# A change to a kernel

A Trainium2 kernel in Tile for eight cores. Each change is traced through the code before it is run; then its result is given, and at the end why.

## The inputs

From the reference program:

~~~python
kernel_name = 'mk_seq_postln_d1_jaxref_r2_a32420'
~~~

The reference program's inputs, by name, type and shape, before any split over the cores:

~~~text
L0_attn_x: bfloat16 [1, 8192, 512]
L0_attn_W_in: bfloat16 [512, 1536]
L0_attn_b_in: bfloat16 [1536]
L0_attn_short_w: bfloat16 [1536, 3]
L0_attn_short_b: bfloat16 [1536]
L0_attn_W1: bfloat16 [3, 64]
L0_attn_b1: bfloat16 [64]
L0_attn_f1: bfloat16 [64]
L0_attn_W2: bfloat16 [64, 64]
L0_attn_b2: bfloat16 [64]
L0_attn_f2: bfloat16 [64]
L0_attn_W3: bfloat16 [64, 512]
L0_attn_b3: bfloat16 [512]
L0_attn_filter_bias: bfloat16 [512]
L0_attn_W_out: bfloat16 [512, 512]
L0_attn_b_out: bfloat16 [512]
L0_ffn_controller: bfloat16 [512, 32, 4]
L0_ffn_f1: bfloat16 [512, 32, 4, 32]
L0_ffn_bias: bfloat16 [32, 4, 32]
L0_ffn_f2: bfloat16 [32, 4, 32, 512]
~~~

## The kernel

This version passes the check below. Parts that the changes do not touch are left out, as marked.

~~~python
import math
import numpy as np
import ml_dtypes
from concourse import mybir
import concourse.bass as bass
from concourse.libnrt import PhysicalAddress, logical_to_physical_core_id
from concourse.kernels.custom_comms.operand import get_peer_info
L = 8192
N = 2 * L
D = 512
G8 = [list(range(8))]
BF = mybir.dt.bfloat16
F32 = mybir.dt.float32
ACT = mybir.ActivationFunctionType
ALU = mybir.AluOpType
# ... lines 16 to 21 stand in the diff
    dv002V dv000A pw5 st6 dv003V dv001A wo6 bn4 ap5 di01 bn6 pw4 tr5 dv012A st7 tv5V dv013A wo7 dv011V
    pw6 dv010A ap4 in01 bn7 ap6 pw7 tr4 iv01 in00 tv4A ap7 eo07 iv00 eo04 ev07A eo05 eo06 ev04V ev05A
    eo02 sh07S eo00 ev06V ev02A eo01 sh04P sh05S lg2 ev00A ev01V sh02P sh06S eo03 mx2 sh00P tr2 sh01S
    ev03A tr3 eq2 tr6 tv2A tv3V tr7 sh03S tv6V mt2 tv7A lg1 pm2V di20 mx1 lg3 dv202A dv203V dv201A eq1
# ... lines 26 to 41 left out
def _bf(a):
    return np.ascontiguousarray(a).astype(ml_dtypes.bfloat16)
def _constants():
    n1 = np.arange(64)[:, None]
    k1 = np.arange(64)[None]
    f1 = np.exp(-2j * np.pi * n1 * (k1 + 0.5) / 128)
    F1 = _bf(np.concatenate([f1.real, f1.imag], axis=1))
    n2 = np.arange(128)[:, None, None]
    kk = np.arange(64)[None, :, None]
    k2 = np.arange(128)[None, None]
    g = np.exp(-2j * np.pi * ((n2 * (2 * kk + 1 + 256 * k2)) % (2 * N)) / (2 * N))
    G = _bf(np.stack([g.real, g.imag], axis=2).reshape(128, 64 * 256))
    a = np.arange(128)
    f = np.exp(2j * np.pi * ((a[:, None] * a[None]) % 128) / 128)
    F = _bf(np.concatenate([f.real, f.imag], axis=1))
    k = np.arange(64)[:, None, None]
# ... lines 58 to 64 stand in the diff
    phase = (np.float32(0.0001) * ang).astype(np.float32)
    c = np.cos(phase).astype(np.float32)
    s = (-np.sin(phase)).astype(np.float32)
    def split(v, n):
        out = []
        r = v.astype(np.float32)
        for _ in range(n):
            h = r.astype(ml_dtypes.bfloat16)
            out.append(h)
            r = r - h.astype(np.float32)
        return out
    pe = np.stack(split(t, 3) + split(c, 3) + split(s, 3))
    PE = np.ascontiguousarray(pe.reshape(9, 8, 1024).transpose(1, 0, 2))
    pc = np.zeros((8, 128, 16), np.float32)
# ... lines 79 to 85 left out
    DL = np.ascontiguousarray(np.broadcast_to(deltas, (128, D)))
    tie = np.linspace(0.0, 1e-6, 32).astype(np.float32)
    TIE = np.zeros((128, 32), ml_dtypes.bfloat16)
    for n, part in enumerate(split(tie, 3)):
        TIE[n] = part
    ident = np.eye(128)
    bd = (np.arange(128)[:, None] // 32 == (np.arange(64)[None] // 16)).astype(np.float32)
    F1p = np.concatenate([F1, np.zeros((64, 128), F1.dtype)], axis=0)
    CB = np.concatenate([_bf(ident), _bf(bd), F1p, F, TIE], axis=1)
    CF = DL
    return dict(CB=CB, CF=CF, G=G, H=H, PE=PE, PC=pc)
def kernel(tc, ins, outs):
    nc = tc.nc
    out = outs[0]
    cn = {k: nc.inline_tensor(v, "hyc_" + k) for k, v in _constants().items()}
    i = ins
    x = i["L0_attn_x"]
# ... lines 103 to 109 stand in the diff
    ):
        cur = [0]
        def at(shape, dt, name, off):
            return mp.tile(shape, dt, name=name, offset=int(off))
        def persist(shape, dt, name):
            sz = int(np.prod(shape[1:])) * mybir.dt.size(dt)
            t = at(shape, dt, name, cur[0])
            cur[0] += (sz + 31) // 32 * 32
            return t
        def ps(shape, dt=F32):
            return pp.tile(shape, dt, name="ps", tag="ps")
        pid = nc.sync.partition_id()
        CB = persist([128, 608], BF, "CB")
        ident = CB[:, 0:128]
        bdmask = CB[:, 128:192]
        F1 = CB[0:64, 192:320]
        Fc = CB[:, 320:576]
        tie = CB[:, 576:608]
        CF = persist([128, 512], F32, "CF")
        DL = CF[:, 0:512]
        PC = persist([128, 16], F32, "PC")
        W1e = persist([9, 64], BF, "W1e")
        W2b = persist([64, 64], BF, "W2b")
        W2f = persist([64, 64], F32, "W2f")
        hv = persist([64, 4], BF, "hv")
        hvf = persist([64, 4], F32, "hvf")
        rowA = persist([24, 128], BF, "rowA")
        rowW = persist([12, 384], BF, "rowW")
# ... lines 138 to 143 stand in the diff
        allone = persist([128, 128], BF, "allone")
        row0 = persist([128, 128], BF, "row0")
        boB = persist([128, 512], BF, "boB")
# ... lines 147 to 153 stand in the diff
        xT = persist([128, 4, 1152], BF, "xT")
        cur[0] = (cur[0] + 1023) // 1024 * 1024
        def region(kb):
            o = cur[0]
            cur[0] += int(kb * KB)
            return o
        rF = region(32.25)
        rG = region(32)
# ... lines 162 to 170 stand in the diff
        kt = at([128, 8, 512], BF, "kt", rZ + 16 * KB)
        vx = at([128, 8, 512], BF, "vx", rZ + 24 * KB)
        pe = at([9, 1024], BF, "pe", rA + 16 * KB)
        W3e = at([65, 512], BF, "W3e", rA + 18 * KB)
        h2 = at([65, 1024], BF, "h2", rA + 20 * KB)
        xh = at([2, 512], BF, "xh", rA + 22 * KB)
        Wst = at([128, 4, 512], BF, "Wst", rS)
        ld = nc.sync.dma_start
        ld2 = nc.scalar.dma_start
        ld3 = nc.gpsimd.dma_start
        W1 = i["L0_attn_W1"]
        Wv = i["L0_attn_W_in"]
        xv = x[0, bass.ds(pid * 1024, 1024), :].rearrange(
# ... lines 184 to 190 stand in the diff
                h, q = hq // 2, hq % 2
                ld(out=xres[:, 4 * h + 2 * q + a, :], in_=xv[h, q, a])
                if a == 0 and hq == 0:
# ... lines 194 to 200 stand in the diff
            if k == 0:
                ld2(out=W2b[:], in_=i["L0_attn_W2"][:, :])
        def hvec(c, nme):
# ... lines 204 to 206 left out
        def chrows(v, r0):
            ld3(out=rowA[r0 + 4 : r0 + 12, :], in_=v[512:1536].rearrange("(m p) -> m p", p=128))
            ld3(out=rowA[r0 : r0 + 4, :], in_=v[0:512].rearrange("(r k j) -> k r j", r=8, k=4, j=16))
        chrows(i["L0_attn_b_in"], 0)
        chrows(i["L0_attn_short_b"], 12)
        sw = i["L0_attn_short_w"]
        ld3(out=rowW[4:12, :], in_=sw[512:1536, :].rearrange("(m p) a -> m (p a)", p=128))
# ... lines 214 to 220 stand in the diff
        for c in range(4):
            ld(out=G[:, 16 * c : 16 * c + 16, :], in_=cn["G"][:, 4096 * c : 4096 * c + 4096].rearrange("p (k c) -> p k c", c=256))
        ld(out=boB[:], in_=i["L0_attn_b_out"][:].rearrange("(o d) -> o d", o=1).broadcast_to([128, 512]))
# ... lines 224 to 232 stand in the diff
        nc.vector.memset(allone[:], 1.0)
# ... lines 234 to 338 stand in the diff
            nc.vector.tensor_tensor(t[0][:], t[0][:], t[1][:], op=ALU.add)
            nc.vector.tensor_tensor(t[2][:], t[2][:], cb[:, 4:12].unsqueeze(2).broadcast_to([128, 8, 4]), op=ALU.add)
# ... lines 341 to 414 stand in the diff
                nc.tensor.matmul(p[:], lhsT=dg0[:, 3 * m + a, :], rhs=uT0[:, h, m, :, a : a + 64], start=a == 0, stop=a == 2)
            return p
        def x0_evac(h, m, p, eng):
            dst = x0s[:, h, :, m, :].rearrange("p q (b i) -> p q b i", i=32)
            src = p[:].rearrange("p (b q i) -> p q b i", q=2, i=32)
            if eng == "A":
# ... lines 421 to 566 stand in the diff
            x0_evac(1, m, bank.pop(("cv", m)), eng)
        def ga(u):
            h, q = u // 2, u % 2
            nc.vector.tensor_tensor(yg[h][:, q], yin[h][:, 4 * q : 4 * q + 4, :], x0s[:, h, q], op=ALU.mult)
        def st(T):
            p = bank["x1", T] = ps([128, 512])
            nc.tensor.matmul(p[:], lhsT=ident, rhs=xres[:, T, :], start=True, stop=False)
            nc.tensor.matmul(p[:], lhsT=row0[:], rhs=boB[:], start=False, stop=False)
        def wo(T):
            h, q, a = T // 4, T // 2 % 2, T % 2
            for k in range(4):
                nc.tensor.matmul(
                    bank["x1", T][:],
                    lhsT=yg[h][:, q, k, 128 * a : 128 * a + 128],
# ... lines 581 to 711 left out
        def se(u):
            for arm in tc.SwitchCoreId([mybir.EngineType.Pool], n=256):
                rank = arm.logical % 8
                if rank:
                    pnc, rid, mask = route_to(arm, 0)
                    for T in (2 * u, 2 * u + 1):
                        cc.remote_dma(
                            gdr[T][rank],
                            og[:, T, :],
                            remote_sem=cc.sems[T],
                            pid=pnc,
# ... lines 723 to 725 left out
        def so(T):
            ov = out[0, :, :].rearrange("(r a t h q i) d -> h q a r t i d", r=8, a=2, t=4, h=2, q=2, i=32)
            h, q, a = T // 4, T // 2 % 2, T % 2
            for arm in tc.SwitchCoreId([mybir.EngineType.Pool, mybir.EngineType.SP], n=256):
                if arm.logical % 8:
                    continue
                cc.wait_entry_barrier(synchronizes=[gdr[T][:]])
                inc = sum(bin(route_to(arm, 0, r)[2]).count("1") for r in range(1, 8))
# ... lines 734 to 759 stand in the diff
    tc.add_manual_dep(inst.ins, other.ins.name, info, reason="order of issue")
def route_to(arm, to, frm=None):
    base = arm.logical - arm.logical % 8
# ... lines 763 to 765 left out
    src = arm.pa if frm is None else addr(frm)
    p = get_peer_info(src, addr(to))
    return p.peer_pid, p.peer_routing_id, p.peer_dma_mask
~~~

## The check

Each version is built for the chip and then run in the instruction-level simulator with its race detector on. The run must end, and the outputs must be finite and agree with the reference within bounds. A version can fail by a data race, a semaphore race, a deadlock, NaN or inf, wrong values, a read of memory that it has not written, or a refusal by the build. The simulator fills memory that was never written with NaN and refuses most reads of bytes that still belong to an earlier tile. Tile gives a tile its slot at its first write; tiles of one tag take their slots in the order in which the code first writes them, while other ready work may be reordered; a deadlock over slots is found when the kernel is built. The race detector takes semaphore waits and drains, with what follows from them, as order. Queue order serves between TensorE's matmuls and transposes, except in the row-tile case below; on another engine it does not order a compute instruction's write after an earlier compute instruction's read, whatever the distance. It also counts as data races, when nothing orders them, two engines on one PSUM bank and 32-partition quadrant, reads included; two matmuls from different row tiles of one tiling mode into one bank and quadrant; and two Pool instructions in which different Q7 cores both read or both write the same 16 partitions, the cores being counted from each operand's start partition. A wait on an engine's compute instruction covers its earlier compute instructions. Most reads of SBUF or PSUM bytes last written under another tensor's name are refused, padding included.

## Change 1, to the kernel above

~~~diff
--- before.py
+++ after.py
@@ -16,6 +16,32 @@
 AX = mybir.AxisListType
 MAGIC = 12582912.0
 ORDER = (
+    """
+    xt0 kd xe0V xt2 xe2V xt4 xe4V xt6 xe6V hp he vc um50 ve um30 kv xt3 dg3 ka1 ut30 dg2 xt5 ka0 kz01V um20 ut50
+    xe5V ua30 um40 kr01 ut20 ub30P um60 kz00V ks01 um70 wx1 ut40 ua50 xt1 wx0 um10 kr00 kn01 xe1V ua40 um00 ut70
+    ub50P ua20 kb1 wx2 ks00 ut10 ua70 ub20P dg0 kn00 xt7 ua10 ub70P xe7V kz11V ub10P ut60 kb0 xe3V kr11 dg1 wx3 ut00
+    ua60 um71 ub40P ks11 kz10A ua00 ue kn11 ub60P kr10 ut71 um31 ub00V uf ed0P ed1P ko7 gt00P um61 ut31 ks10 ua71
+    ko4 gt30P ko5 kn10 kt7 um11 ut61 kt4 ub71P ko0 kt5 ko3 ko2 ut11 kt0 ko6 gt20P ko1 kt2 um21 kt1 gt10P um41 ua11
+    ut21 kt6 um01 ub11P kt3 ut41 vt0 ua21 vt1 ek vt2 vw0V ut01 xu011 ub21P ua41 xu021 vw2V xv011A um51 ub41P ua31
+    vw1A ua01 xv021A xu001 ub31P ut51 ua61 xu031 xu101 ub01V ub61P xv031V xv001A xu030 xv101A gt01V ha01 ua51 xv030A
+    gt31P ha07 ha04 hb01A gt21V ha00 ub51V ha03 hb04A ha05 xg3P hb07V ha02 hb03A gt11P ha15 hb05V hb02A ha06 ha17
+    hb15A hb06V ha11 vt5 hb17A vt6 hb00V vt4 vw5A vt3 vw6V vt7 vw4A hn01 ha10 vw7V vw3A ha14 hc07 hn00 hb10A hb14V
+    ex hc05 hb11A hd07V hc01 hd05A hc06 hd01A hc02 hd06A hc00 hd02A hc03 hd00A ha13 hd03A ha16 hb13V hc04 hb16A ha12
+    hd04A ja04 wl hb12V ja06 jb04A ja00 ja05 jb06V jb00A ja03 ja01 hn11 jb05A ja02 jb01V ja07 jb03A hc15 jb07V jb02A
+    hc14 hd15A hn10 hc17 jn00 hd14A hc12 jn01 hd17A jc00 hd12V jc02 jd00A jc01 jd02A jc03 jd01A jc04 jd03A jp001V
+    jp000P hc10 jp010V ja16 hd10A ja13 jp011V hc16 hc13 hd16A jz01V jy01P jc05 jz00V hd13A jy00V hc11 jq00A jq01V
+    jd05V jd04A jc07 jb16A jb13V jc06 jp021P jd07A ja11 hd11V ja17 jd06A ja15 jb11V ja12 jb17A ja10 jp031V jb12A
+    ja14
+    """,
+    """
+    xu100 jp030P jb15A jb10V xu111 jb14A jp020V xu020 xv111A jn10 xu000 xv100A jn11 xv020A jz02P jc10 jy02V xv000A
+    jz03V jc11 jy03V jq03A xg0V xg2P jc12 jq02V jd10A jd11V jc13 jd12A la02 jp100V jp101P jd13A la05 lb02A jp111V
+    la07 lb05A jp110V la04 lb07A jc14 jy11V jz11P lb04A jz10V jc15 jy10V jq10A jc17 jd15A jd14V jc16 jd17A jq11V
+    la00 jp120V jp121P fl0 jd16A la03 lb00A jp130V fl1 la01 lb03A jp131V la06 lb01A xu131 jz13V jy13P lb06A jz12V
+    xu110 jq13A jy12V xv131A xu010 jq12V xv110A la11 xv010A la12 lb11A xg1P la16 lb12A la13 lb16A la17 lb13A la15
+    lb17A la10 lb15A la14 lb10A xu120 lb14A xu121 xv120A ma01 xv121A ma00 mb01A ma03 mb00V ma02 mb03A ma10 mb02V
+    ma13 mb10A ey0 ma12 mb13V ma11 mb12A cw3 mb11V cw2 cx3A ey1 cw1 cx2A cw0 cx1A xu130 cx0A xv130V
+    """,
     """
     cv1 ga1 ga0 st1 cve1A st0 wo0 wo1 bn0 st3 bn1 pw0 wo3 ap0 pw1 cv2 bn3 ap1 tr0 cve2V cv0 pw3 tv0A tr1
     cve0A cv3 tv1V ap3 lg0 cve3V st2 mx0 wo2 ga2 eq0 ga3 st4 bn2 mt0 st5 pm0A wo5 pw2 di00 bn5 wo4 ap2
@@ -58,7 +84,7 @@
     t1 = np.arange(128)[None, :, None]
     t2 = np.arange(64)[None, None]
     th = 2 * np.pi * (((t1 + 128 * t2) * (2 * k + 1)) % (2 * N)) / (2 * N)
-    H = _bf(np.stack([2.0 / N * np.cos(th), -2.0 / N * np.sin(th)], axis=1).reshape(128, 128 * 64))
+    H = _bf(np.stack([2.0 / N * np.cos(th), -2.0 / N * np.sin(th)], axis=0).reshape(128, 128 * 64))
     j = (L - 1 - np.arange(L)).astype(np.float32)
     t = (j / np.float32(L - 1)).astype(np.float32)
     ang = (np.float32(2.0 * math.pi) * j / np.float32(L)).astype(np.float32)
@@ -103,7 +129,6 @@
     KB = 1024
     with (
         tc.sbuf_pool(name="main", bufs=1) as mp,
-        tc.sbuf_pool(name="tmp", bufs=2) as tp,
         tc.sbuf_pool(name="small", bufs=4) as sp,
         tc.psum_pool(name="ps", bufs=8) as pp,
         tc.tile_pool(name="dr", bufs=1, space=bass.MemoryType.DRAM) as dp,
@@ -138,6 +163,7 @@
         vec = persist([128, 60], F32, "vec")
         cb = persist([128, 12], F32, "cb")
         edge = persist([128, 2, 12], F32, "edge")
+        ends = [persist([128, 8, 4], F32, "ends%d" % a) for a in range(3)]
         fbias = persist([128, 1], BF, "fbias")
         fbiasf = persist([128, 1], F32, "fbiasf")
         half = persist([128, 1], F32, "half")
@@ -147,7 +173,8 @@
         fb = persist([128, 128], BF, "fb")
         ctrl = persist([128, 4, 128], BF, "ctrl")
         xres = persist([128, 8, 512], BF, "xres")
-        WO = persist([128, 4, 512], BF, "WO")
+        rWO = cur[0]
+        cur[0] += 4 * KB
         dg0 = persist([128, 12, 128], BF, "dg0")
         Wx0 = persist([128, 4, 4, 128], BF, "Wx0")
         rX = cur[0]
@@ -162,9 +189,11 @@
         rK = region(16)
         rZ = region(32)
         rA = region(24)
-        rS = region(17)
+        rS = region(16)
+        rT = region(12)
         Wvx = at([128, 4, 1024], BF, "Wvx", rF)
-        uc = [at([128, 4, 1024], BF, "uc%d" % s, rF + 16.25 * KB + 8 * KB * s) for s in range(2)]
+        uc = [at([128, 4, 1024], BF, "uc%d" % s, rF + (8, 24.25)[s] * KB) for s in range(2)]
+        uT0 = at([128, 2, 4, 8, 66], BF, "uT0", rF + 16 * KB)
         G = at([128, 64, 256], BF, "G", rG)
         xinK = at([64, 128, 64], BF, "xinK", rK)
         xinX = at([64, 128, 64], BF, "xinX", rZ)
@@ -184,7 +213,9 @@
             "(a t h q i) d -> h q a t i d", a=2, t=4, h=2, q=2, i=32
         )
         ld2(out=CB[:], in_=cn["CB"][:, :])
+        ld2(out=CF[:], in_=cn["CF"][:, :])
         nc.vector.memset(fb[:], 0.0)
+        ld(out=PC[:], in_=cn["PC"][bass.ds(pid, 1), :, :].rearrange("a p c -> (a p) c"))
         pid7 = (pid + 7) % 8
         for a in range(2):
             for hq in range(4):
@@ -194,7 +225,6 @@
                     ld(out=pe[:], in_=cn["PE"][bass.ds(pid, 1), :, :].rearrange("a k t -> (a k) t"))
             if a == 0:
                 ld(out=xh[:], in_=x[0, bass.ds(pid7 * 1024 + 1022, 2), :])
-                ld(out=PC[:], in_=cn["PC"][bass.ds(pid, 1), :, :].rearrange("a p c -> (a p) c"))
         ld2(out=W1e[:], in_=W1[:, :].unsqueeze(1).broadcast_to([3, 3, 64]))
         for k in range(4):
             ld2(out=Wvx[:, k, :], in_=Wv[128 * k : 128 * k + 128, 512:1536])
@@ -214,7 +244,6 @@
         ld3(out=rowW[0:4, :], in_=sw[0:512, :].rearrange("(r k j) a -> k r (j a)", r=8, k=4, j=16))
         hvec(2, "b2")
         hvec(3, "f2")
-        ld(out=CF[:], in_=cn["CF"][:, :])
         ld(out=W3e[0:64, :], in_=i["L0_attn_W3"][:, :])
         ld(out=W3e[64:65, :], in_=i["L0_attn_b3"][:].rearrange("(o d) -> o d", o=1))
         ld(out=Wst[:], in_=Wv[:, 0:512].rearrange("(k p) c -> p k c", p=128))
@@ -224,9 +253,6 @@
         fbv = i["L0_attn_filter_bias"][bass.ds(pid * 64, 64)].rearrange("(p o) -> p o", o=1)
         ld(out=fbias[0:64, :], in_=fbv)
         ld(out=fbias[64:128, :], in_=fbv)
-        wov = i["L0_attn_W_out"][:, :].rearrange("(r k j) o -> k r j o", r=8, k=4, j=16)
-        for k in range(4):
-            ld(out=WO[:, k, :], in_=wov[k])
         ld(out=ctrl[:], in_=i["L0_ffn_controller"][:, :, :].rearrange("(k p) e s -> p k (e s)", p=128))
         ld(out=fb[0:32, :], in_=i["L0_ffn_bias"][:, :, :].rearrange("e s f -> e (s f)"))
         nc.vector.memset(half[:], -0.5)
@@ -234,105 +260,172 @@
         nc.vector.memset(row0[:], 0.0)
         nc.vector.memset(row0[0:1, :], 1.0)
         nc.vector.memset(h2[64:65, :], 1.0)
-        def sin_layer(z, col, c, dst):
-            zf = at([64, 512], F32, "zf%d%d" % (c, col), rA + 2 * KB * c)
-            rd = at([64, 512], F32, "rd%d%d" % (c, col), rA + 4 * KB + 2 * KB * c)
-            nc.vector.tensor_scalar(
-                zf[:], z, hvf[:, col + 1 : col + 2], hvf[:, col : col + 1], op0=ALU.mult, op1=ALU.add
-            )
-            nc.gpsimd.tensor_scalar(rd[:], zf[:], MAGIC, -MAGIC, op0=ALU.add, op1=ALU.add)
-            nc.gpsimd.tensor_tensor(zf[:], zf[:], rd[:], op=ALU.subtract)
-            nc.scalar.activation(dst, zf[:], ACT.Sin, scale=6.2831845)
+        bank = {}
+        ops = {}
+        def op(f):
+            ops[f.__name__.rstrip("_")] = f
+            return f
+        def run(names):
+            for w in names.split():
+                k = w.rstrip("ASVP0123456789")
+                ops[k](*[int(c) if c.isdigit() else c for c in w[len(k) :]])
+        def put(eng, dst, src):
+            if eng == "A":
+                nc.scalar.copy(dst, src)
+            else:
+                nc.vector.tensor_copy(dst, src)
+        def vp(eng):
+            return nc.gpsimd if eng == "P" else nc.vector
+        @op
+        def xt(T):
+            p = bank["xt", T] = ps([128, 4, 128], BF)
+            for k in range(4):
+                nc.tensor.transpose(p[:, k, :], xres[:, T, 128 * k : 128 * k + 128], ident)
+        @op
+        def xe(T, eng):
+            h, q, a = T // 4, T // 2 % 2, T % 2
+            dst = xT[:, :, 2:1026].rearrange("p k (a t h q i) -> p k a t h q i", a=2, t=4, h=2, q=2, i=32)[:, :, a, :, h, q, :]
+            put(eng, dst, bank.pop(("xt", T))[:].rearrange("p k (t i) -> p k t i", i=32))
+        @op
+        def hp():
+            p = bank["hp"] = ps([128, 4, 2], BF)
+            for k in range(4):
+                nc.tensor.transpose(p[:, k, :], xh[:, 128 * k : 128 * k + 128], ident[0:2, 0:2])
+        @op
+        def he():
+            nc.vector.tensor_scalar(xT[:, :, 0:2], bank.pop("hp")[:], PC[:, 8:9], None, op0=ALU.mult)
+        @op
+        def vc():
+            p = bank["vc"] = ps([128, 64], BF)
+            nc.tensor.transpose(p[:, 0:24], rowA[:], ident[0:24, 0:24])
+            for a in range(3):
+                nc.tensor.transpose(
+                    p[:, 24 + 12 * a : 36 + 12 * a],
+                    rowW[:].rearrange("m (p a) -> m a p", a=3)[:, a, :],
+                    ident[0:12, 0:12],
+                )
+        @op
+        def ve():
+            nc.vector.tensor_copy(vec[:], bank.pop("vc")[:, 0:60])
+            w = [vec[:, 24 + 12 * a : 36 + 12 * a] for a in range(3)]
+            bin_, tt = vec[:, 0:12], nc.vector.tensor_tensor
+            tt(edge[:, 0], w[0], w[1], op=ALU.add)
+            tt(edge[:, 1], w[0], bin_, op=ALU.mult)
+            tt(cb[:], edge[:, 0], w[2], op=ALU.add)
+            tt(edge[:, 0], edge[:, 0], bin_, op=ALU.mult)
+            tt(cb[:], cb[:], bin_, op=ALU.mult)
+            nc.vector.tensor_scalar(edge[:], edge[:], PC[:, 9:10], None, op0=ALU.mult)
+            tt(cb[:], cb[:], vec[:, 12:24], op=ALU.add)
+        def tap(m, a):
+            return vec[:, 24 + 12 * a + m : 25 + 12 * a + m]
+        @op
+        def dg(m):
+            for a in range(3):
+                nc.vector.tensor_scalar(dg0[:, 3 * m + a, :], ident, tap(m, a), None, op0=ALU.mult)
+        @op
+        def wx(k):
+            wsrc = Wst[:, k, :].rearrange("p (r m j) -> p m r j", r=8, m=4, j=16)
+            for m in range(4):
+                nc.gpsimd.tensor_copy(Wx0[:, k, m, :].rearrange("p (r j) -> p r j", j=16), wsrc[:, m])
         h1 = [at([64, 512], F32, "h1%d" % c, rA + 8 * KB + 2 * KB * c) for c in range(2)]
-        def k_vectors():
-            nc.vector.tensor_copy(W2f[:], W2b[:])
+        dec = [
+            at([128, 512], F32, "dec%d" % n, (rZ + 24 * KB + 2 * KB * n, rA + 12 * KB + 2 * KB * (n - 4), rWO + 2 * KB * (n - 6))[max(n // 2 - 1, 0)])
+            for n in range(8)
+        ]
+        @op
+        def kv():
             nc.vector.tensor_copy(hvf[:], hv[:])
             nc.vector.tensor_scalar(hvf[:, 1:4:2], hvf[:, 1:4:2], 1.0 / (2 * math.pi), None, op0=ALU.mult)
             nc.vector.tensor_tensor(hvf[:, 0:4:2], hvf[:, 0:4:2], hvf[:, 1:4:2], op=ALU.mult)
-        def k_layer1(c):
-            z1 = ps([64, 512])
-            nc.tensor.matmul(z1[:], lhsT=W1e[:], rhs=pe[:, 512 * c : 512 * c + 512], start=True, stop=True)
-            sin_layer(z1[:], 0, c, h1[c][:])
-        def k_layer2(c):
-            z2 = ps([64, 512])
-            nc.tensor.matmul(z2[:], lhsT=W2f[:], rhs=h1[c][:], start=True, stop=True)
-            sin_layer(z2[:], 2, c, h2[0:64, 512 * c : 512 * c + 512])
-        dec = [at([128, 512], F32, "dec%d" % n, rZ + 2 * KB * n) for n in range(8)]
-        def k_decay(n):
-            nc.scalar.activation(dec[n][:], DL, ACT.Exp, scale=PC[:, n : n + 1])
-        def k_out(n):
-            kp = ps([128, 512])
-            nc.tensor.matmul(kp[:], lhsT=h2[:, 128 * n : 128 * n + 128], rhs=W3e[:], start=True, stop=True)
-            nc.vector.tensor_tensor(kt[:, n, :], kp[:], dec[n][:], op=ALU.mult)
-        def x_transpose(a):
-            for hq in range(4):
-                h, q = hq // 2, hq % 2
-                T = 4 * h + 2 * q + a
-                tp4 = ps([128, 4, 128], BF)
-                for k in range(4):
-                    nc.tensor.transpose(tp4[:, k, :], xres[:, T, 128 * k : 128 * k + 128], ident)
-                dst = xT[:, :, 2:1026].rearrange("p k (a t h q i) -> p k a t h q i", a=2, t=4, h=2, q=2, i=32)[:, :, a, :, h, q, :]
-                src = tp4[:].rearrange("p k (t i) -> p k t i", i=32)
-                if hq % 2 == 0:
-                    nc.vector.tensor_copy(dst, src)
-                else:
-                    nc.scalar.copy(dst, src)
-        def vectors():
-            tps = ps([128, 64], BF)
-            nc.tensor.transpose(tps[:, 0:24], rowA[:], ident[0:24, 0:24])
-            for a in range(3):
-                nc.tensor.transpose(
-                    tps[:, 24 + 12 * a : 36 + 12 * a],
-                    rowW[:].rearrange("m (p a) -> m a p", a=3)[:, a, :],
-                    ident[0:12, 0:12],
-                )
-            nc.vector.tensor_copy(vec[:], tps[:, 0:60])
-            w = [vec[:, 24 + 12 * a : 36 + 12 * a] for a in range(3)]
-            bin_, tt = vec[:, 0:12], nc.vector.tensor_tensor
-            tt(edge[:, 0], w[0], w[1], op=ALU.add)
-            tt(cb[:], edge[:, 0], w[2], op=ALU.add)
-            tt(cb[:], cb[:], bin_, op=ALU.mult)
-            tt(cb[:], cb[:], vec[:, 12:24], op=ALU.add)
-            tt(edge[:, 0], edge[:, 0], bin_, op=ALU.mult)
-            tt(edge[:, 1], w[0], bin_, op=ALU.mult)
-            nc.vector.tensor_scalar(edge[:], edge[:], PC[:, 9:10], None, op0=ALU.mult)
-        def diags():
-            for m in range(4):
-                for a in range(3):
-                    nc.vector.tensor_scalar(
-                        dg0[:, 3 * m + a, :], ident, vec[:, 24 + 12 * a + m : 25 + 12 * a + m], None, op0=ALU.mult
-                    )
-        def wcols(m, k):
-            return Wx0[:, k, m, :] if m < 4 else Wvx[:, k, 128 * (m - 4) : 128 * (m - 4) + 128]
-        def tap(m, a):
-            return vec[:, 24 + 12 * a + m : 25 + 12 * a + m]
-        def u_conv(m, c):
-            p = ps([128, 512])
+            nc.vector.tensor_copy(W2f[:], W2b[:])
+        @op
+        def kd():
+            for n in range(8):
+                nc.scalar.activation(dec[n][:], DL, ACT.Exp, scale=PC[:, n : n + 1])
+        @op
+        def ka(c):
+            p = bank["k", 0, c] = ps([64, 512])
+            nc.tensor.matmul(p[:], lhsT=W1e[:], rhs=pe[:, 512 * c : 512 * c + 512], start=True, stop=True)
+        @op
+        def kb(c):
+            p = bank["k", 1, c] = ps([64, 512])
+            nc.tensor.matmul(p[:], lhsT=W2f[:], rhs=h1[c][:], start=True, stop=True)
+        zfs, rds = {}, {}
+        @op
+        def kz(l, c, eng):
+            zf = zfs[c] = at([64, 512], F32, "zf%d%d" % (l, c), rA + 2 * KB * c)
+            z = bank.pop(("k", l, c))[:]
+            f, b = hvf[:, 2 * l + 1 : 2 * l + 2], hvf[:, 2 * l : 2 * l + 1]
+            if eng == "A":
+                nc.scalar.activation(zf[:], z, ACT.Identity, scale=f, bias=b)
+            else:
+                nc.vector.tensor_scalar(zf[:], z, f, b, op0=ALU.mult, op1=ALU.add)
+        @op
+        def kr(l, c):
+            rd = rds[c] = at([64, 512], F32, "rd%d%d" % (l, c), rA + 4 * KB + 2 * KB * c)
+            nc.vector.tensor_scalar(rd[:], zfs[c][:], MAGIC, -MAGIC, op0=ALU.add, op1=ALU.add)
+        @op
+        def ks(l, c):
+            nc.vector.tensor_tensor(zfs[c][:], zfs[c][:], rds[c][:], op=ALU.subtract)
+        @op
+        def kn(l, c):
+            dst = h2[0:64, 512 * c : 512 * c + 512] if l else h1[c][:]
+            nc.scalar.activation(dst, zfs[c][:], ACT.Sin, scale=6.2831845)
+        @op
+        def ko(n):
+            p = bank["ko", n] = ps([128, 512])
+            nc.tensor.matmul(p[:], lhsT=h2[:, 128 * n : 128 * n + 128], rhs=W3e[:], start=True, stop=True)
+        @op
+        def kt_(n):
+            nc.vector.tensor_tensor(kt[:, n, :], bank.pop(("ko", n))[:], dec[n][:], op=ALU.mult)
+        def taps(j):
+            o = (rS + 4 * KB, rT)[j // 4] + 3 * KB * (j % 4)
+            return [at([128, 512], BF, "tap%d%d" % (a, j), o + KB * a)[:, 0:510] for a in range(3)]
+        tps = {}
+        @op
+        def um(j, c):
+            p = bank["u", j] = ps([128, 512])
             for k in range(4):
                 nc.tensor.matmul(
-                    p[:], lhsT=wcols(m, k), rhs=xT[:, k, 510 * c : 510 * c + 512], start=k == 0, stop=k == 3
+                    p[:],
+                    lhsT=Wvx[:, k, 128 * j : 128 * j + 128],
+                    rhs=xT[:, k, 510 * c : 510 * c + 512],
+                    start=k == 0,
+                    stop=k == 3,
                 )
-            o = uc[m // 8][:, m % 4, 510 * c : 510 * c + 510]
-            t = tp.tile([128, 512], F32, name="t", tag="Xq")[:, 0:510]
-            nc.scalar.activation(t[:], p[:, 2:512], ACT.Identity, scale=tap(m, 2), bias=cb[:, m : m + 1])
-            if c == 0 or m % 2:
-                s0 = tp.tile([128, 1024], BF, name="s0", tag="P1")[:, 0:510]
-                s1 = tp.tile([128, 1024], BF, name="s1", tag="P2")[:, 0:510]
-                nc.scalar.activation(s0[:], p[:, 0:510], ACT.Identity, scale=tap(m, 0))
-                nc.vector.scalar_tensor_tensor(s1[:], p[:, 1:511], tap(m, 1), t[:], op0=ALU.mult, op1=ALU.add)
-                (nc.vector if c else nc.gpsimd).tensor_tensor(o, s1[:], s0[:], op=ALU.add)
-            else:
-                nc.vector.scalar_tensor_tensor(t[:], p[:, 1:511], tap(m, 1), t[:], op0=ALU.mult, op1=ALU.add)
-                nc.vector.scalar_tensor_tensor(o, p[:, 0:510], tap(m, 0), t[:], op0=ALU.mult, op1=ALU.add)
-            if c == 0:
-                o = o[:, 0:2]
-                nc.gpsimd.tensor_tensor(o, o, edge[:, :, m], op=ALU.add)
-        def u_end():
-            p = ps([128, 8, 8])
-            for m in range(4, 12):
+        @op
+        def ut(j, c):
+            p, m = bank["u", j], j + 4
+            t, s0, _ = tps[j] = taps(j)
+            nc.scalar.activation(t, p[:, 2:512], ACT.Identity, scale=tap(m, 2), bias=cb[:, m : m + 1])
+            nc.scalar.activation(s0, p[:, 0:510], ACT.Identity, scale=tap(m, 0))
+        @op
+        def ua(j, c):
+            t, _, s1 = tps[j]
+            nc.vector.scalar_tensor_tensor(s1, bank.pop(("u", j))[:, 1:511], tap(j + 4, 1), t, op0=ALU.mult, op1=ALU.add)
+        @op
+        def ub(j, c, eng):
+            _, s0, s1 = tps[j]
+            vp(eng).tensor_tensor(uc[j // 4][:, j % 4, 510 * c : 510 * c + 510], s1, s0, op=ALU.add)
+        @op
+        def ed(s, eng):
+            o = uc[s][:, :, 0:2]
+            vp(eng).tensor_tensor(o, o, edge[:, :, 4 + 4 * s : 8 + 4 * s].rearrange("p t m -> p m t"), op=ALU.add)
+        @op
+        def ue():
+            p = bank["ue"] = ps([128, 8, 8])
+            for j in range(8):
                 for k in range(4):
-                    nc.tensor.matmul(p[:, m - 4, 0:6], lhsT=wcols(m, k), rhs=xT[:, k, 1020:1026], start=k == 0, stop=k == 3)
-            t = [tp.tile([128, 8, 4], F32, name="e%d" % a) for a in range(3)]
+                    nc.tensor.matmul(
+                        p[:, j, 0:6],
+                        lhsT=Wvx[:, k, 128 * j : 128 * j + 128],
+                        rhs=xT[:, k, 1020:1026],
+                        start=k == 0,
+                        stop=k == 3,
+                    )
+        @op
+        def uf():
+            t, p = ends, bank.pop("ue")
             for a in range(3):
                 wa = vec[:, 28 + 12 * a : 36 + 12 * a].unsqueeze(2).broadcast_to([128, 8, 4])
                 nc.vector.tensor_tensor(t[a][:], p[:, :, a : a + 4], wa, op=ALU.mult)
@@ -341,74 +434,153 @@
             for s in range(2):
                 ms = slice(4 * s, 4 * s + 4)
                 nc.vector.tensor_tensor(uc[s][:, :, 1020:1024], t[0][:, ms], t[2][:, ms], op=ALU.add)
-        def gated(ct, c):
+        @op
+        def gt(ct, c, eng):
             sl = slice(510 * c, 510 + 514 * c)
             o = uc[0][:, ct, sl]
-            (nc.vector if c else nc.gpsimd).tensor_tensor(o, o, uc[1][:, ct, sl], op=ALU.mult)
-        def vx_transpose(n):
-            p = ps([128, 4, 128], BF)
+            vp(eng).tensor_tensor(o, o, uc[1][:, ct, sl], op=ALU.mult)
+        @op
+        def vt(n):
+            p = bank["vt", n] = ps([128, 4, 128], BF)
             for ct in range(4):
                 nc.tensor.transpose(p[:, ct, :], uc[0][:, ct, 128 * n : 128 * n + 128], ident)
-            dst = vx[:, n, :].rearrange("p (c j) -> p c j", j=128)
-            if n % 2:
-                nc.vector.tensor_copy(dst, p[:])
+        @op
+        def vw(n, eng):
+            put(eng, vx[:, n, :].rearrange("p (c j) -> p c j", j=128), bank.pop(("vt", n))[:])
+        sent = {}
+        def send(c, key, sem, dst, src, pattern, sizes=None):
+            inc = c.remote_dma_broadcast_einops(dst, src, remote_sem=c.sems[sem], rearrange=pattern, sizes=sizes)
+            sent[key] = c.last_trigger
+            c.wait_inc(c.sems[sem], inc, acquire=[dst])
+        A2A = "R p n (S c) -> S (R n) p c"
+        cc1 = cc2 = None
+        @op
+        def ek():
+            send(cc1, "k", 0, xinK[:], kt[:], A2A)
+        @op
+        def ex():
+            send(cc1, "x", 1, xinX[:], vx[:], A2A)
+        AT = {f: [at([128, 64, 3, 32], BF, "A%s%d" % (f, hc), rA + 12 * KB * hc) for hc in range(2)] for f in "hj"}
+        Ks = [at([128, 64, 2, 32], BF, "Ks%d" % hc, rS + 8 * KB * hc) for hc in range(2)]
+        Xqs = [at([128, 16, 2, 32], BF, "Xq%d" % u, rT + 2 * KB * (u % 2)) for u in range(8)]
+        Ps = [[at([128, 16, 2, 32], BF, "P%d%d" % (r, u), rT + 4 * KB + 2 * KB * (2 * r + u % 2)) for u in range(8)] for r in range(2)]
+        Z = [at([128, 3, 64, 32], BF, "Z%d" % hc, rZ + (16, 0)[hc] * KB) for hc in range(2)]
+        C = at([128, 128, 64], BF, "C", rF)
+        def transform(f, xin):
+            def s1(hc, c4):
+                p = bank[f, "s1", hc, c4] = ps([128, 4, 2, 64])
+                for c in range(4):
+                    nc.tensor.matmul(p[:, c], lhsT=xin[:, :, 32 * hc + 4 * c4 + c], rhs=F1, start=True, stop=True)
+            def s1e(hc, c4, eng):
+                dst = AT[f][hc][:, :, 1:3, 4 * c4 : 4 * c4 + 4].rearrange("p k r c -> p c r k")
+                put(eng, dst, bank.pop((f, "s1", hc, c4))[:])
+            def s1n(hc, k4):
+                A, ksl = AT[f][hc], slice(32 * k4, 32 * k4 + 32)
+                nc.vector.tensor_scalar(A[:, ksl, 0, :], A[:, ksl, 2, :], -1.0, None, op0=ALU.mult)
+            def s2(hc, k8):
+                A = AT[f][hc]
+                p = bank[f, "s2", hc, k8] = ps([128, 8, 2, 32])
+                for kk in range(8):
+                    k = 8 * k8 + kk
+                    nc.tensor.matmul(p[:, kk], lhsT=G[:, k, 0:128], rhs=A[:, k, 1:3, :], start=True, stop=False)
+                    nc.tensor.matmul(p[:, kk], lhsT=G[:, k, 128:256], rhs=A[:, k, 0:2, :], start=False, stop=True)
+            ops.update({f + "a": s1, f + "b": s1e, f + "n": s1n, f + "c": s2})
+        transform("h", xinK)
+        transform("j", xinX)
+        @op
+        def hd(hc, k8, eng):
+            put(eng, Ks[hc][:, 8 * k8 : 8 * k8 + 8], bank.pop(("h", "s2", hc, k8))[:])
+        @op
+        def jd(hc, k8, eng):
+            Xq = Xqs[4 * hc + k8 // 2]
+            put(eng, Xq[:, 8 * (k8 % 2) : 8 * (k8 % 2) + 8], bank.pop(("j", "s2", hc, k8))[:])
+        @op
+        def jp(hc, q, r, eng):
+            u = 4 * hc + q
+            kb_ = Ks[hc][:, 16 * q : 16 * q + 16, r : r + 1, :].broadcast_to([128, 16, 2, 32])
+            vp(eng).tensor_tensor(Ps[r][u][:], Xqs[u][:], kb_, op=ALU.mult)
+        @op
+        def jy(hc, q, eng):
+            u = 4 * hc + q
+            vp(eng).tensor_tensor(Z[hc][:, 1, 16 * q : 16 * q + 16, :], Ps[0][u][:, :, 0], Ps[1][u][:, :, 1], op=ALU.subtract)
+        @op
+        def jz(hc, q, eng):
+            u = 4 * hc + q
+            vp(eng).tensor_tensor(Z[hc][:, 2, 16 * q : 16 * q + 16, :], Ps[0][u][:, :, 1], Ps[1][u][:, :, 0], op=ALU.add)
+        @op
+        def jq(hc, q, eng):
+            z = Z[hc][:, :, 16 * q : 16 * q + 16]
+            if eng == "A":
+                nc.scalar.activation(z[:, 0], z[:, 2], ACT.Identity, scale=-1.0)
             else:
-                nc.scalar.copy(dst, p[:])
-        A2A = "R p n (S c) -> S (R n) p c"
-        x_transpose(0)
-        hp = ps([128, 4, 2], BF)
-        for k in range(4):
-            nc.tensor.transpose(hp[:, k, :], xh[:, 128 * k : 128 * k + 128], ident[0:2, 0:2])
-        nc.vector.tensor_scalar(xT[:, :, 0:2], hp[:], PC[:, 8:9], None, op0=ALU.mult)
-        k_vectors()
-        k_layer1(0)
-        k_layer1(1)
-        vectors()
-        u_conv(4, 0)
-        for n in range(8):
-            k_decay(n)
-        u_conv(8, 0)
-        k_layer2(0)
-        k_layer2(1)
-        u_conv(5, 0)
-        x_transpose(1)
-        u_conv(9, 0)
-        for j, m in enumerate((6, 10, 7, 11)):
-            k_out(2 * j)
-            k_out(2 * j + 1)
-            u_conv(m, 0)
-        exchange(tc, xinK[:], kt[:], A2A)
-        for ct in range(4):
-            gated(ct, 0)
-        for m in (4, 8, 5, 9, 6, 10, 7, 11):
-            u_conv(m, 1)
-        u_end()
-        for ct in range(4):
-            gated(ct, 1)
-        for n in range(8):
-            vx_transpose(n)
-        sent = exchange(tc, xinX[:], vx[:], A2A)
-        for k in range(4):
-            wsrc = Wst[:, k, :].rearrange("p (r m j) -> p m r j", r=8, m=4, j=16)
-            for m in range(4):
-                nc.gpsimd.tensor_copy(Wx0[:, k, m, :].rearrange("p (r j) -> p r j", j=16), wsrc[:, m])
-        nc.vector.tensor_copy(fbiasf[:], fbias[:])
-        diags()
-        uT0 = at([128, 2, 4, 8, 66], BF, "uT0", rF + 8 * KB)
+                nc.vector.tensor_scalar(z[:, 0], z[:, 2], -1.0, None, op0=ALU.mult)
+        @op
+        def la(hc, c4):
+            p = bank["l", hc, c4] = ps([128, 4, 128])
+            for c in range(4):
+                ch = 4 * c4 + c
+                for z0, f in ((1, 0), (0, 128)):
+                    nc.tensor.matmul(
+                        p[:, c], lhsT=Z[hc][:, z0 : z0 + 2, :, ch].rearrange("p r k -> p (r k)"), rhs=Fc[:, f : f + 128], start=f == 0, stop=f > 0
+                    )
+        @op
+        def lb(hc, c4, eng):
+            dst = C[:, :, 32 * hc + 4 * c4 : 32 * hc + 4 * c4 + 4].rearrange("p t c -> p c t")
+            put(eng, dst, bank.pop(("l", hc, c4))[:])
+        H = at([128, 128, 64], BF, "H", rK)
+        WO = at([128, 4, 512], BF, "WO", rWO)
+        f1w = at([128, 4, 4096], BF, "f1w", rG)
+        f1v = i["L0_ffn_f1"][:, :, :, :].rearrange("(k p) e s f -> p k (e s f)", p=128)
+        @op
+        def wl():
+            after(tc, ld(out=H[:], in_=cn["H"][:, :].rearrange("p (t u) -> p t u", u=64)), sent["x"])
+            wov = i["L0_attn_W_out"][:, :].rearrange("(r k j) o -> k r j o", r=8, k=4, j=16)
+            for k in range(4):
+                ld(out=WO[:, k, :], in_=wov[k])
+        @op
+        def fl(k):
+            return ld(out=f1w[:, k, :], in_=f1v[:, k, :])
+        Ys = [at([128, 8, 256], BF, "Y%d" % h, rZ + 4 * KB * h) for h in range(2)]
+        yin = [at([128, 8, 256], BF, "yin%d" % h, rZ + (12, 28)[h] * KB) for h in range(2)]
+        yg = [at([128, 2, 4, 256], BF, "yg%d" % h, rZ + 16 * KB + 4 * KB * h) for h in range(2)]
+        @op
+        def ma(h, tb):
+            p = bank["m", h, tb] = ps([128, 8, 64])
+            for t in range(8):
+                for q in range(2):
+                    t1 = 64 * h + 32 * q + 8 * tb + t
+                    nc.tensor.matmul(
+                        p[64 * q : 64 * q + 64, t, :], lhsT=C[:, t1, :], rhs=H[:, t1, :], start=True, stop=True
+                    )
+        @op
+        def mb(h, tb, eng):
+            dst = Ys[h][:].rearrange("p s (u t) -> p t s u", t=32)[:, 8 * tb : 8 * tb + 8]
+            src = bank.pop(("m", h, tb))[:].rearrange("p t (s u) -> p t s u", u=8)
+            if eng == "A":
+                nc.scalar.activation(dst, src, ACT.Identity, bias=fbiasf[:])
+            else:
+                nc.vector.tensor_scalar(dst, src, fbiasf[:], None, op0=ALU.add)
+        @op
+        def ey(h):
+            send(cc2, "y", h, yin[h][:], Ys[h][:], "R (a j) S c -> S (R j) a c", sizes={"j": 16})
         x0s = at([128, 2, 2, 4, 256], BF, "x0s", rF + 24.25 * KB)
-        def x0_u(h, m, c):
-            p = ps([128, 4, 66])
+        @op
+        def xu(h, m, c):
+            p = bank["xu", h, m, c] = ps([128, 4, 66])
             for k in range(4):
                 src = xT[:, k, 64 * h : 64 * h + 1024].rearrange("p (b s) -> p b s", s=128)
                 nc.tensor.matmul(p[:], lhsT=Wx0[:, k, m, :], rhs=src[:, 4 * c : 4 * c + 4, 0:66], start=k == 0, stop=k == 3)
-            dst = uT0[:, h, m, 4 * c : 4 * c + 4, :]
-            if h == 0 or m % 2 == 0:
+        @op
+        def xv_(h, m, c, eng):
+            dst, p = uT0[:, h, m, 4 * c : 4 * c + 4, :], bank.pop(("xu", h, m, c))
+            if eng == "A":
                 nc.scalar.activation(dst, p[:], ACT.Identity, bias=vec[:, m : m + 1])
             else:
                 nc.vector.tensor_scalar(dst, p[:], vec[:, m : m + 1], None, op0=ALU.add)
-            if h == 0 and c == 0:
-                edge = uT0[:, 0, m, 0, 0:2]
-                nc.gpsimd.tensor_scalar(edge, edge, PC[:, 8:9], None, op0=ALU.mult)
+        @op
+        def xg(m, eng):
+            first = uT0[:, 0, m, 0, 0:2]
+            vp(eng).tensor_scalar(first, first, PC[:, 8:9], None, op0=ALU.mult)
         def x0_mm(h, m):
             p = ps([128, 512])
             for a in range(3):
@@ -421,146 +593,37 @@
                 nc.scalar.activation(dst, src, ACT.Identity, bias=vec[:, 12 + m : 13 + m])
             else:
                 nc.vector.tensor_scalar(dst, src, vec[:, 12 + m : 13 + m], None, op0=ALU.add)
-        def x0_conv(h, m):
-            x0_evac(h, m, x0_mm(h, m), "A")
-        def x0_list(h):
-            us = [lambda m=m, c=c: x0_u(h, m, c) for m in range(4) for c in range(2)]
-            return us + [lambda m=m: x0_conv(h, m) for m in range(4)]
-        x0_units = iter(x0_list(0))
-        def fill(n=1):
-            for _ in range(n):
-                f = next(x0_units, None)
-                if f:
-                    f()
-        def s1(xin, A, hc):
-            for c4 in range(8):
-                p = ps([128, 4, 2, 64])
-                for c in range(4):
-                    nc.tensor.matmul(p[:, c], lhsT=xin[:, :, 32 * hc + 4 * c4 + c], rhs=F1, start=True, stop=True)
-                dst = A[:, :, 1:3, 4 * c4 : 4 * c4 + 4].rearrange("p k r c -> p c r k")
-                for r in range(2):
-                    if r == 0:
-                        nc.scalar.copy(dst[:, :, r], p[:, :, r])
-                    else:
-                        nc.vector.tensor_copy(dst[:, :, r], p[:, :, r])
-            for k4 in range(2):
-                ksl = slice(32 * k4, 32 * k4 + 32)
-                nc.vector.tensor_scalar(A[:, ksl, 0, :], A[:, ksl, 2, :], -1.0, None, op0=ALU.mult)
-        def s2(A, k8):
-            p = ps([128, 8, 2, 32])
-            for kk in range(8):
-                k = 8 * k8 + kk
-                nc.tensor.matmul(p[:, kk], lhsT=G[:, k, 0:128], rhs=A[:, k, 1:3, :], start=True, stop=False)
-                nc.tensor.matmul(p[:, kk], lhsT=G[:, k, 128:256], rhs=A[:, k, 0:2, :], start=False, stop=True)
-            return p
-        AK = [at([128, 64, 3, 32], BF, "AK%d" % hc, rA + 12 * KB * hc) for hc in range(2)]
-        Ks = [at([128, 64, 2, 32], BF, "Ks%d" % hc, rS + 8 * KB * hc) for hc in range(2)]
-        for hc in range(2):
-            s1(xinK, AK[hc], hc)
-        for hc in range(2):
-            for k8 in range(8):
-                p = s2(AK[hc], k8)
-                ksl = slice(8 * k8, 8 * k8 + 8)
-                if k8 % 2 == 0:
-                    nc.scalar.copy(Ks[hc][:, ksl], p[:])
-                else:
-                    nc.vector.tensor_copy(Ks[hc][:, ksl], p[:])
-        H = at([128, 128, 64], BF, "H", rK)
-        after(tc, ld(out=H[:], in_=cn["H"][:, :].rearrange("p (t u) -> p t u", u=64)), sent)
-        AXt = [at([128, 64, 3, 32], BF, "AX%d" % hc, rA + 12 * KB * hc) for hc in range(2)]
-        ZA = [at([128, 64, 2, 32], BF, "ZA%d" % hc, rZ + 16 * KB * hc) for hc in range(2)]
-        ZB = [at([128, 64, 2, 32], BF, "ZB%d" % hc, rZ + 16 * KB * hc + 8 * KB) for hc in range(2)]
-        C = at([128, 128, 64], BF, "C", rA)
-        def mult(hc):
-            for q in range(4):
-                Xq = tp.tile([128, 16, 2, 32], BF, name="Xq")
-                for kk in range(2):
-                    p = s2(AXt[hc], 2 * q + kk)
-                    nc.scalar.copy(Xq[:, 8 * kk : 8 * kk + 8], p[:])
-                ksl = slice(16 * q, 16 * q + 16)
-                fill(2)
-                K_, za, zb = Ks[hc], ZA[hc], ZB[hc]
-                P1 = tp.tile([128, 16, 2, 32], BF, name="P1")
-                P2 = tp.tile([128, 16, 2, 32], BF, name="P2")
-                for P, r in ((P1, 0), (P2, 1)):
-                    kb = K_[:, ksl, r : r + 1, :].broadcast_to([128, 16, 2, 32])
-                    nc.vector.tensor_tensor(P[:], Xq[:], kb, op=ALU.mult)
-                nc.vector.tensor_tensor(za[:, ksl, 0, :], P1[:, :, 0], P2[:, :, 1], op=ALU.subtract)
-                nc.vector.tensor_tensor(za[:, ksl, 1, :], P1[:, :, 1], P2[:, :, 0], op=ALU.add)
-                nc.gpsimd.tensor_copy(zb[:, ksl, 1, :], za[:, ksl, 0, :])
-                nc.vector.tensor_scalar(zb[:, ksl, 0, :], za[:, ksl, 1, :], -1.0, None, op0=ALU.mult)
-        def s3(hc):
-            for c4 in range(8):
-                p = ps([128, 4, 128])
-                for c in range(4):
-                    ch = 4 * c4 + c
-                    for z, f in ((ZA, 0), (ZB, 128)):
-                        nc.tensor.matmul(
-                            p[:, c],
-                            lhsT=z[hc][:, :, :, ch].rearrange("p k r -> p (k r)"),
-                            rhs=Fc[:, f : f + 128],
-                            start=f == 0,
-                            stop=f > 0,
-                        )
-                dst = C[:, :, 32 * hc + 4 * c4 : 32 * hc + 4 * c4 + 4].rearrange("p t c -> p c t")
-                if c4 % 2 == 0:
-                    nc.scalar.copy(dst, p[:])
-                else:
-                    nc.vector.tensor_copy(dst, p[:])
-        for hc in range(2):
-            s1(xinX, AXt[hc], hc)
-        mult(0)
-        mult(1)
-        s3(0)
-        s3(1)
-        fill(99)
-        f1w = at([128, 4, 4096], BF, "f1w", rG)
-        f1v = i["L0_ffn_f1"][:, :, :, :].rearrange("(k p) e s f -> p k (e s f)", p=128)
-        for k in range(4):
-            ld(out=f1w[:, k, :], in_=f1v[:, k, :])
-        Ys = [at([128, 8, 256], BF, "Y%d" % h, rZ + 4 * KB * h) for h in range(2)]
-        yin = [at([128, 8, 256], BF, "yin%d" % h, rZ + 8 * KB + 4 * KB * h) for h in range(2)]
-        yg = [at([128, 2, 4, 256], BF, "yg%d" % h, rZ + 16 * KB + 4 * KB * h) for h in range(2)]
-        for h in range(2):
-            for tb in range(4):
-                p = ps([128, 8, 64])
-                for t in range(8):
-                    for q in range(2):
-                        t1 = 64 * h + 32 * q + 8 * tb + t
-                        nc.tensor.matmul(
-                            p[64 * q : 64 * q + 64, t, :], lhsT=C[:, t1, :], rhs=H[:, t1, :], start=True, stop=True
-                        )
-                dst = Ys[h][:].rearrange("p s (u t) -> p t s u", t=32)[:, 8 * tb : 8 * tb + 8]
-                src = p[:].rearrange("p t (s u) -> p t s u", u=8)
-                for hh in range(2):
-                    tsl = slice(4 * hh, 4 * hh + 4)
-                    if hh == 0:
-                        nc.scalar.activation(dst[:, tsl], src[:, tsl], ACT.Identity, bias=fbiasf[:])
-                    else:
-                        nc.vector.tensor_scalar(dst[:, tsl], src[:, tsl], fbiasf[:], None, op0=ALU.add)
-            sent = exchange(tc, yin[h][:], Ys[h][:], "R (a j) S c -> S (R j) a c", sizes={"j": 16})
-        for f in x0_list(1)[:8]:
-            f()
+        @op
+        def cw(m):
+            bank["cw", m] = x0_mm(0, m)
+        @op
+        def cx(m, eng):
+            x0_evac(0, m, bank.pop(("cw", m)), eng)
+        nc.vector.tensor_copy(fbiasf[:], fbias[:])
+        ET = mybir.EngineType
+        engines = {ET.PE, ET.Activation, ET.DVE, ET.Pool, ET.SP}
+        with tc.manual_schedule(engines=engines):
+            with tc.collective(replica_groups=G8, shared_outs=[xinK[:], xinX[:]], sems=2) as cc1:
+                run(ORDER[0])
+            with tc.collective(replica_groups=G8, shared_outs=[yin[0][:], yin[1][:]], sems=2) as cc2:
+                run(ORDER[1])
+        for k in range(2, 4):
+            after(tc, fl(k), sent["y"])
         f2w = [at([128, 8, 512], BF, "f2w%d" % k, rF + 8 * KB * k) for k in range(4)]
         f2v = i["L0_ffn_f2"][:, :, :, :].rearrange("(b e) s f d -> (e s f) b d", b=32)
         for k in range(4):
-            after(tc, ld(out=f2w[k][:], in_=f2v[:, 8 * k : 8 * k + 8, :]), sent)
+            after(tc, ld(out=f2w[k][:], in_=f2v[:, 8 * k : 8 * k + 8, :]), sent["y"])
         x1 = xres
         og = xres
         gdr = [dp.tile([8, 128, 512], BF, name="gdr%d" % T) for T in range(8)]
         dT = [at([128, 4, 128, 8], BF, "dT%d" % u, (rA, rK)[u // 2] + 8 * KB * (u % 2)) for u in range(4)]
         inn = [at([128, 32, 32], BF, "inn%d" % u, rA + 16 * KB + 2 * KB * u) for u in range(4)]
         int2 = [at([128, 8, 512], BF, "int2%d" % u, (rZ, rS)[u // 2] + 8 * KB * (u % 2)) for u in range(4)]
-        x1T = [at([128, 4, 256], BF, "x1T%d" % u, rZ + 24 * KB + 2 * KB * u) for u in range(4)]
+        x1T = [at([128, 4, 256], BF, "x1T%d" % u, (rZ + 24 * KB, rX + 4 * KB)[u // 2] + 2 * KB * (u % 2)) for u in range(4)]
         pmT = [at([128, 256], BF, "pmT%d" % u, rX + 512 * u) for u in range(4)]
         pms = [at([128, 2, 128], BF, "pm%d" % u, rX + 2 * KB + 512 * u) for u in range(4)]
         bd8 = bdmask[:, 0:64:2]
-        bank, mvs, rss, cc = {}, {}, {}, None
-        def put(eng, dst, src):
-            if eng == "A":
-                nc.scalar.copy(dst, src)
-            else:
-                nc.vector.tensor_copy(dst, src)
+        mvs, rss, cc = {}, {}, None
         def cv(m):
             bank["cv", m] = x0_mm(1, m)
         def cve(m, eng):
@@ -734,26 +797,15 @@
                 cc.wait_inc(cc.sems[T], inc, acquire=[gdr[T][:]])
                 nc.sync.dma_start(out=ov[h, q, a, 1:8], in_=gdr[T][1:8].rearrange("r (t i) d -> r t i d", i=32))
                 nc.sync.dma_start(out=ov[h, q, a, 0], in_=og[:, T, :])
-        ops = dict(
+        ops.update(
             cv=cv, cve=cve, ga=ga, st=st, wo=wo, bn=bn, pw=pw, ap=ap, tr=tr, tv=tv, lg=lg, mx=mx, eq=eq, mt=mt, pm=pm, di=di,
             dv=dv, iv=iv, eo=eo, ev=ev, sh=sh, co=co, fb=fb_, fp=fp, fa=fa, se=se, so=so,
         )
         ops["in"] = in_
-        def run(names):
-            for w in names.split():
-                k = w.rstrip("ASVP0123456789")
-                ops[k](*[int(c) if c.isdigit() else c for c in w[len(k) :]])
-        ET = mybir.EngineType
-        with tc.manual_schedule(engines={ET.PE, ET.Activation, ET.DVE, ET.Pool, ET.SP}):
-            run(ORDER[0])
+        with tc.manual_schedule(engines=engines):
+            run(ORDER[2])
             with tc.collective(replica_groups=G8, shared_outs=[g[:] for g in gdr], sems=8) as cc:
-                run(ORDER[1])
-def exchange(tc, dst, src, pattern, sizes=None):
-    with tc.collective(replica_groups=G8, shared_outs=[dst], sems=1) as cc:
-        (recv,) = cc.sems
-        inc = cc.remote_dma_broadcast_einops(dst, src, remote_sem=recv, rearrange=pattern, sizes=sizes)
-        cc.wait_inc(recv, inc, acquire=[dst])
-        return cc.last_trigger
+                run(ORDER[3])
 def after(tc, inst, other, sync=True):
     kind, why = mybir.DependencyClass, mybir.DependencyReason
     info = mybir.DependencyInfo(kind.Sync, why.DATA) if sync else mybir.DependencyInfo(kind.NoSync, why.SCHED_ONLY)
~~~

### Trace

1. The diff, in order.
- ORDER gains two strings, so there are now four.
- H is stacked on axis 0.
- Pool `tmp` goes; `ends` is added; WO becomes the hole rWO; rS goes from 17 to 16 KB and rT (12 KB) is new.
- uc1 moves to rF+24.25 KB, uT0 to rF+16 KB.
- The CF and PC loads move earlier; the WO load moves into `wl`.
- The straight-line body becomes named ops over `bank`; taps become BF; dec is scattered.
- ZA/ZB become one Z of three planes; C moves to rF.
- Four single exchanges become cc1 (xinK, xinX) and cc2 (yin0, yin1), two semaphores each.
- x1T2 and x1T3 move to rX+4 KB; yin moves to rZ+12 KB and rZ+28 KB.

2. H and Z. Does the row order agree? `th` is [64,128,64]. Axis 0 gives [2,64,...], so row = 64r+k. `la` takes `Z[hc][:, z0 : z0 + 2, :, ch].rearrange("p r k -> p (r k)")`: column 64r+k, so C's partition is 64r+k. The r stride of 64·32 equals 64 k strides of 32, so the merge is legal. Planes: Z1 = real, Z2 = imaginary, Z0 = −Z2. z0=1 gives (re, im) with F's real half, z0=0 gives (−im, re) with the imaginary half, as ZA and ZB did. They agree.

3. Space. Old rS plus tmp: 17 KB, 12 KB of Xq/P1/P2, and the small e tiles. New: 16+12 KB and 384 B of `ends`. The sum does not grow.

4. First half of the convolution, c=0. um50 reads xT columns 0..511. xe0, xe2, xe4, xe6 fill 2..513 and `he` fills 0..1, all ahead of um50. c=1: um71 reads 510..1021 and needs T=1,3,5,7. xe5V opens the second line; xe1V, xe7V and xe3V follow; um71 comes after xe3V. `ue` reads 1020..1025, also later.

5. Edges. ed0P and ed1P follow ub for j=5,3,2,7,1,4,6,0 at c=0. `"p t m -> p m t"` gives [128,4,2], matching `uc[s][:, :, 0:2]`. gt00P follows both. For c=1, uf writes 1020..1023 before any gt at c=1; gt01V follows ub41P and ub01V, gt21V follows ub61P, gt11P follows ub51V. vt0..vt2 touch columns 0..383 only and follow gt00, gt30, gt20, gt10. vt3 crosses 510 and comes after gt11P. Nothing is read early.

6. `ve` reorders: cb takes edge0 + w2 before edge0 is multiplied by bin. The values are w0+w1+w2 times bin, plus the short bias: the same sum.

7. PSUM slots: does a ninth tile get written before a reader in code order frees one? ORDER[0]: after um20 six live (um50, um30, xt3, xt5, ka0, um20; kz01V freed ka1). xe5V 5, ua30 4, um40 5, um60 6, kz00V 5, um70 6, ua50 5, xt1 6, um10 7, xe1V 6. The ko burst: um31 and um61 live, ko1 brings 7, um21 after kt2 again 7, um41 after kt1 7. vt2 gives 7, then vw0V frees one, xu011 7, ua41 6. Later stages hold at most four or so. The peak is 7 of 8; no slot cycle.

8. Overlaid tiles: does any new tile get its first write before the older tile's last reader?
- dec0..3 lie on vx (rZ+24 KB). vw0V comes after kt3, the last kt. dec6 and dec7 lie on WO; `wl` is much later.
- Ah0/Aj0: jb04A comes after hc04, the last hc0. Ah1/Aj1: jb16A comes after hc11, the last hc1.
- Z0 (rZ+16..28 KB) lies on kt and vx; jz01V and jy01P come after ek and ex.
- Z1 (rZ+0..12 KB) lies on xinX; first written in ORDER[1], after ja14.
- C (rF+0..16 KB) lies on Wvx and uc0; lb02 comes after um51 and vt7.
- H lies on xinK; `wl` follows ha12, the last ha.
- Y0 and Y1 lie on Z1; mb01 follows every la1.
- Taps: the second trip for j=7 (ut71) follows ub70P, j=4 (ut41) follows ub40P, j=0 (ut01) follows ub00V.
All run forward in the written order.

9. Xq and Ps rotate by u%2. Xq2 (jd05V) follows jp001V and jp000P; Ps1[2] (jp021P) follows jz00V and jy00V; jp100V follows jz02P and jy02V; jp120V follows jz10V and jy10V; jp131V follows jz11P and jy11V. la02 follows jq00, jq01, jq03, jq02; la11 follows jq12V, the last negation. hc07 precedes hn00 but reads k 56..63, which hn01 wrote; hc05 likewise.

10. Collectives: can a peer's write hit bytes still used here? xinX is rZ+0..16 KB; dec has left that range, so nothing local is there at cc1's entry. yin0 is rZ+12..16 KB and yin1 rZ+28..32 KB: Z1 ends at 12 and Z0 at 28, so neither meets a yin that a peer may fill early. xinX's readers all stand in ORDER[0], before cc2. Each send has its own semaphore and one `wait_inc` with `acquire=[dst]`, so no wait can be met by the other send's increments.

11. Source reuse inside cc1: Z0 is written while cc1 is open, over kt and vx, the remote sources, and H over xinK. Tile's own tracking of accessors must order these; the DMA's read of vx is a traced access under its own tile. No printed line shows a later accessor. This stays the least visible spot.

12. Later tiles. x1T2 and x1T3 take rX+4..8 KB of xT's 9 KB; pmT and pms end at 4 KB. The last xT reader, xu130, is in ORDER[1]. f2w2 and f2w3 lie on uT0 and x0s, read by cv and ga after the loads in code; the loads stand outside the manual schedule, so they can be held until release, and nothing before cv needs them. f1w: fl0 follows jc16, G's last reader.

13. Engines. Pool's compute ops in ORDER[0] and ORDER[1] (ub, ed, gt, jp, jy, jz, wx, xg) touch only SBUF; PSUM is read by ACT and DVE alone, as in ut and then ua on one bank, an order that Tile's bank tracking gives. All matmul outputs fit one 2 KB bank. In `la` each column group opens and closes before the next `start`, so the bit clearing that the Trainium skill's PSUM page describes loses nothing.

14. Precision: t and s0 were F32 and BF, and t is now BF, one more rounding of about 2^-9 on a value that goes to BF anyway.

15. No step ended in a fault. The riskiest access is Z0 over vx within cc1; jz01V after ex, with the tracked read, closes it. The forecast is a pass, with some doubt over the collective's unseen bookkeeping.

Verdict before the run: it passes the check (chance of passing: 77 in 100).

### Result

The version passed the check.

## Why change 1 passed

A near version deadlocked:

~~~text
concourse.bass_interp.DeadlockException: Deadlock detected!
Tile ps_399 (needed by I-400, InstMatmult from kernel.py::286) is waiting for a slot of tag 'ps' (without tag= or offset=, a tile's tag is its name) of pool 'ps' (bufs=8); all of that tag's slots are held by ps_302, ps_315, ps_324, ps_347, ps_351, ps_363, ps_376, ps_384.
Tile dec6_209 (needed by I-270, InstActivation from kernel.py::347) is waiting for a slot of tag 'offset=16832 bytes=2048 bufs=1 align_bytes=32' of pool 'main' (bufs=1); live tiles on the bytes of that tag's free slots: WO_132.
If the tiles on a line above must be live at the same time, raise bufs= for their tag or give some of them another tag.
[cut]
~~~

From that version to this one:

~~~diff
--- before.py
+++ after.py
@@ -175,5 +175,5 @@
         xres = persist([128, 8, 512], BF, "xres")
         rWO = cur[0]
-        WO = persist([128, 4, 512], BF, "WO")
+        cur[0] += 4 * KB
         dg0 = persist([128, 12, 128], BF, "dg0")
         Wx0 = persist([128, 4, 4, 128], BF, "Wx0")
@@ -256,7 +256,4 @@
         ld(out=ctrl[:], in_=i["L0_ffn_controller"][:, :, :].rearrange("(k p) e s -> p k (e s)", p=128))
         ld(out=fb[0:32, :], in_=i["L0_ffn_bias"][:, :, :].rearrange("e s f -> e (s f)"))
-        wov = i["L0_attn_W_out"][:, :].rearrange("(r k j) o -> k r j o", r=8, k=4, j=16)
-        for k in range(4):
-            ld(out=WO[:, k, :], in_=wov[k])
         nc.vector.memset(half[:], -0.5)
         nc.vector.memset(allone[:], 1.0)
@@ -532,4 +529,5 @@
             put(eng, dst, bank.pop(("l", hc, c4))[:])
         H = at([128, 128, 64], BF, "H", rK)
+        WO = at([128, 4, 512], BF, "WO", rWO)
         f1w = at([128, 4, 4096], BF, "f1w", rG)
         f1v = i["L0_ffn_f1"][:, :, :, :].rearrange("(k p) e s f -> p k (e s f)", p=128)
@@ -537,4 +535,7 @@
         def wl():
             after(tc, ld(out=H[:], in_=cn["H"][:, :].rearrange("p (t u) -> p t u", u=64)), sent["x"])
+            wov = i["L0_attn_W_out"][:, :].rearrange("(r k j) o -> k r j o", r=8, k=4, j=16)
+            for k in range(4):
+                ld(out=WO[:, k, :], in_=wov[k])
         @op
         def fl(k):
~~~

The place most easily broken is the 4 KB at rWO, now used twice. `dec` puts n=6 and n=7 at `rWO + 2 * KB * (n - 6)`, and `WO` lies on the same bytes.

Adding the persistent tiles up to `xres` gives rWO = 16832, the offset in the near version's message. There `WO` was loaded before `run(ORDER[0])`. The message shows dec6 waiting and `WO_132` live on its bytes. The reader of `WO` is likely `wo`, in ORDER[2] (its rhs line is left out), so `WO` cannot be released first. `kd` is the second name of ORDER[0]. Its activations stand ahead of the later ScalarE work, so PE fills all eight `ps` slots and ps_399 waits too.

The rule comes from the check and the message: a tile takes its slot at its first write and must wait while a live tile holds the bytes.

Here the hole is only reserved by `cur[0] += 4 * KB`, and the first write of `WO` is `ld(out=WO[:, k, :], in_=wov[k])` inside `wl`. In ORDER[0] `kt7` and `kt6`, the readers of dec7 and dec6, come before `wl`; `wo0` comes in ORDER[2]. The near version's cycle is found at build, so no program reaches a chip.

The trace in hindsight. The forecast was right. Step 8 decided it, in one clause: "dec6 and dec7 lie on WO; `wl` is much later". It quoted no reader, and step 15 named Z0 over vx instead.

False:
- Step 1, "uc1 moves to rF+24.25 KB": uc1 already stood there (16.25 + 8 KB); uc0 moved, from rF+16.25 KB to rF+8 KB.
- Step 5, "j=5,3,2,7,1,4,6,0": false only as an order, which is 3,5,2,7,1,4,6,0; `ed0P` and `ed1P` do follow all eight.
- Step 7, "at most four or so": ORDER[0] reaches five live at hc13 and again at hc11 (jc04, ja16, ja13, jc05, hc11). The peak of 7 stands.
- Step 9, "hc05 likewise": hc05 comes after hn00.
- Step 14, "one more rounding": for even m at c=1 the old path kept F32 to the end, so t, s0 and s1 add three.

Step 11 rested on a guess about tracking. The pass settles its doubt, and the rounding, for the simulator only.

To carry over. When a change lays a scratch tile, written in a manual schedule, on bytes of a tile loaded from DRAM, check that the scratch tile's first write does not stand in code between the load, as that tile's first write, and the loaded tile's last reader; moving the tile's definition alone does not show this.
